# A change to a kernel

A Trainium2 kernel in raw Bass. Each change is traced through the code before it is run; then its result is given, and at the end why.

## The inputs

The reference program's inputs, by name, type and shape:

~~~text
x: float32 [6250, 256]
src: int32 [200000]
dst: int32 [200000]
edge_weight: float32 [200000]
node_vec: float32 [6250]
L0_gnn_gat_w: float32 [256, 256]
L0_gnn_gat_a_src: float32 [4, 64]
L0_gnn_gat_a_tgt: float32 [4, 64]
L0_gnn_gat_b: float32 [256]
L0_gnn_ln_local_g: float32 [256]
L0_gnn_ln_local_b: float32 [256]
L0_gnn_ln_global_g: float32 [256]
L0_gnn_ln_global_b: float32 [256]
L0_gnn_ln2_g: float32 [256]
L0_gnn_ln2_b: float32 [256]
L0_gnn_in_proj_w: float32 [512, 256]
L0_gnn_conv_w: float32 [256, 4]
L0_gnn_conv_b: float32 [256]
L0_gnn_x_proj_w: float32 [48, 256]
L0_gnn_dt_proj_w: float32 [256, 16]
L0_gnn_dt_proj_b: float32 [256]
L0_gnn_A_log: float32 [256, 16]
L0_gnn_D_param: float32 [256]
L0_gnn_out_proj_w: float32 [256, 256]
L0_gnn_wl: float32 [256, 256]
L0_gnn_wg: float32 [256, 256]
L0_gnn_ff1_w: float32 [512, 256]
L0_gnn_ff1_b: float32 [512]
L0_gnn_ff2_w: float32 [256, 512]
L0_gnn_ff2_b: float32 [256]
L0_ffn_Wg: float32 [256, 8]
L0_ffn_bg: float32 [8]
L0_ffn_W1: float32 [8, 256, 512]
L0_ffn_b1: float32 [8, 512]
L0_ffn_W2: float32 [8, 512, 256]
L0_ffn_b2: float32 [8, 256]
~~~

## The kernel

This version passes the check below. Parts that the changes do not touch are left out, as marked.

~~~python
from contextlib import ExitStack
import numpy as np
import concourse.bass as bass
from concourse import mybir
ALU = mybir.AluOpType
ACT = mybir.ActivationFunctionType
F32 = mybir.dt.float32
BF16 = mybir.dt.bfloat16
I32 = mybir.dt.int32
AX_X = mybir.AxisListType.X
RMAX = bass.bass_isa.ReduceOp.max
P = 128
N, D, E = 6250, 256, 200000
NT = -(-N // P)
NP = NT * P
LAST = N - (NT - 1) * P
TG = 7
KD = D // P
NH, FO = 4, 64
ROW = D + NH
SC = 512
NJ = SC // P
ES = -(-E // SC)
NQ = ES + NT - 1
QT = 4
EC = QT * P - (NT - 1)
GU = 4
SRC_HI, SRC_LO = NP // FO, FO
DC = 1564
DB = 34
NS, DR, CONV = 16, 16, 4
TC, RB = 224, 112
TS = TC // RB
# ... lines 34 to 37 left out
NE, HID = 8, 512
HT = HID // P
TOP = 2
RX = D + 1
PR = 2 * P
# ... lines 43 to 50 stand in the diff
def apart(eng, passed):
    eng.sem_inc(passed, 1)
def from_one(nc, *sems):
    for x in sems:
        nc.gpsimd.sem_inc(x, 1)
    nc.all_engine_barrier()
def from_sixteen(sp, w, dram, *sems):
    for n, x in enumerate(sems):
        sp.dma_start(dram["spare"][n], w["iota"][0:16, 0:16]).then_inc(x, 16)
    for x in sems:
        sp.wait_ge(x, 16)
class Slot:
    def __init__(self, i, n):
        self.i, self.n, self.number = i, n, i * BODY + n
    def __add__(self, slots):
        return Slot(self.i, self.n + slots)
    def __sub__(self, slots):
        return Slot(self.i, self.n - slots)
    def of(self, length):
        return self.i * (BODY // length) + self.n // length
class Steps:
    def __init__(self, eng, sem, i=0, per=0, first=1):
        self.eng, self.sem, self.i, self.per, self.n, self.first = eng, sem, i, per, 0, first
    def __call__(self, ins, wait=True):
        self.n += 1
        ins.then_inc(self.sem, 1)
# ... lines 77 to 79 left out
    def wait(self):
        self.eng.wait_ge(self.sem, self.first + self.i * self.per + self.n)
    def end(self):
        assert self.n == self.per, (self.sem, self.n, self.per)
def build(nc, a, out):
    ctx = ExitStack()
    with ctx:
        def keep(name, shape, dt=F32):
            return ctx.enter_context(nc.sbuf_tensor(name, shape, dt))
        held = []
        def sem(name):
            held.append(nc.alloc_semaphore(name=name))
            return held[-1]
        def stage(run, *more):
            run(nc, sem, w, *more)
# ... lines 95 to 98 left out
        w = {
            "iota": keep("iota", [P, 512]), "part": keep("part", [P, 1]), "ident": keep("ident", [P, P]),
            "before": keep("before", [P, P]), "ones": keep("ones", [P, P]),
            "score": keep("score", [P, NT, 2 * NH]),
            "rank": keep("rank", [P, NT], I32), "eps": keep("eps", [P, 1]),
        }
# ... lines 105 to 110 stand in the diff
            "routed_x": nc.dram_tensor("routed_x", [(NE * CAP + 1) * PR, RX], F32).ap(),
            "spare": nc.dram_tensor("spare", [TG, 16, 16], F32).ap(),
            "out": out,
        }
        stage(constants)
        with nc.sbuf_tensor("XN", [P, NT, D], F32) as XN:
            w.update(XN=XN)
            stage(project, a, dram)
# ... lines 119 to 125 stand in the diff
                    nc.sbuf_tensor("taken", [P, NE], F32) as taken, nc.sbuf_tensor("plan", [1, 2, EP], I32) as plan_of:
                w.update(W2=W2, taken=taken, plan=plan_of)
                stage(nodes, a, dram)
                stage(plan, dram)
                stage(experts, a, dram)
def constants(nc, sem, w):
    drawn, step = sem("iota_drawn"), sem("const_step")
    from_one(nc, drawn, step)
    with nc.sbuf_tensor("iota_i", [P, 512], I32) as iota_i, nc.sbuf_tensor("part_i", [P, 1], I32) as part_i, \
            nc.Block() as block:
        @block.gpsimd
        def _(pool):
            nc.gpsimd.iota(iota_i[:], pattern=[[1, 512]], base=0, channel_multiplier=0).then_inc(drawn, 1)
            nc.gpsimd.iota(part_i[:], pattern=[[1, 1]], base=0, channel_multiplier=1).then_inc(drawn, 1)
# ... lines 140 to 143 left out
            done(nc.vector.tensor_copy(w["iota"][:], iota_i[:]))
            done(nc.vector.tensor_copy(w["part"][:], part_i[:]))
            done(nc.vector.memset(w["ones"][:], 1.0))
            done(nc.vector.memset(w["eps"][:], EPS))
            done(nc.vector.tensor_scalar(w["ident"][:], w["iota"][:, 0:P], w["part"][:, 0:1], None, ALU.is_equal))
            done(nc.vector.tensor_scalar(w["before"][:], w["iota"][:, 0:P], w["part"][:, 0:1], None, ALU.is_lt))
def project(nc, sem, w, a, dram):
    loaded = [sem(f"x_loaded{j}") for j in range(TG)]
    w_loaded, scaled, stats, root = sem("gat_w_loaded"), sem("x_scaled"), sem("x_stats"), sem("x_root")
    turned, turned_sb, rows, rows_sb = sem("xn_turned"), sem("xn_turned_sb"), sem("proj_rows"), sem("proj_rows_sb")
    stored = [sem(f"table_stored{j}") for j in range(TG)]
    passed = sem("passed")
    wv, wv_sb, eps_set, kept = sem("score_weights"), sem("score_weights_sb"), sem("eps_set1"), sem("score_kept")
    with ExitStack() as ctx:
        sb = lambda n, s, t=F32: ctx.enter_context(nc.sbuf_tensor(n, s, t))
        ps = lambda n, s: ctx.enter_context(nc.psum_tensor(n, s, F32))
# ... lines 160 to 164 left out
        pT = [ps(f"px_pt{b}", [P, KD, P]) for b in range(2)]
# ... lines 166 to 172 left out
        def _(sp):
# ... lines 174 to 176 left out
            with sp.Fori(0, NT // TG) as i:
                for j in range(TG):
                    sp.wait_ge(scaled, 1 + i * TG)
# ... lines 180 to 211 left out
                nc.vector.tensor_copy(w["score"][:, bass.ds(i * TG, TG), :], TR[:, :, D:]).then_inc(kept, 1)
# ... lines 213 to 224 left out
        def _(pe):
# ... lines 226 to 232 left out
            with pe.Fori(0, NT // TG) as i:
                def turn(j):
                    pe.wait_ge(scaled, 1 + i * TG + j + 1)
                    pe.wait_ge(turned_sb, 1 + i * TG + max(j - 1, 0))
                    for k in range(KD):
                        mm = nc.tensor.transpose(pT[j % 2][:, k, :], XS[:, j, k * P:(k + 1) * P], w["ident"][:])
                    mm.then_inc(turned, 1)
# ... lines 240 to 261 left out
def degrees(nc, sem, w, a, dram):
    loaded, split, hot, hot_used, keyed, stored = (sem(f"deg_{n}") for n in (
        "loaded", "split", "hot", "hot_used", "keyed", "stored"))
    with ExitStack() as ctx:
        sb = lambda n, s, t=F32: ctx.enter_context(nc.sbuf_tensor(n, s, t))
        src, hi_i, lo_i = sb("dg_src", [P, DC], I32), sb("dg_hi", [P, DC], I32), sb("dg_lo", [P, DC], I32)
        hi, lo, iota = sb("dg_hif", [P, DC], BF16), sb("dg_lof", [P, DC], BF16), sb("dg_iota", [P, P], BF16)
# ... lines 269 to 288 left out
            done(nc.vector.tensor_copy(iota[:], w["iota"][:, 0:P]))
# ... lines 290 to 314 left out
def ranks(nc, sem, w, a, dram):
    loaded, turned, part, placed, stored, kept, blank, below, summed, one = (sem(f"rank_{n}") for n in (
        "loaded", "turned", "part", "placed", "stored", "kept", "blank", "below", "summed", "one"))
    with ExitStack() as ctx:
        sb = lambda n, s, t=F32: ctx.enter_context(nc.sbuf_tensor(n, s, t))
        KB, KC, less = sb("rk_kb", [P, NP]), sb("rk_kc", [P, NT]), sb("rk_less", [P, 2, NP], BF16)
        KR, pK = sb("rk_kr", [NT, P]), ctx.enter_context(nc.psum_tensor("rk_pk", [P, NT], F32))
        same, R, RF = sb("rk_same", [P, 2, P]), sb("rk_r", [P, NT, 3]), sb("rk_rf", [P, NT])
        ONE, after, ALL = sb("rk_one", [P, 1], BF16), sb("rk_after", [P, P]), sb("rk_all", [P, NT])
        pC = ctx.enter_context(nc.psum_tensor("rk_pc", [P, NT], F32))
        Z, ZR = sb("rk_blank", [RB, 2 * TS, D]), sb("rk_blank_row", [P, 2, RX])
# ... lines 326 to 338 left out
        def _(pe):
            pe.wait_ge(loaded, 32)
            nc.tensor.transpose(pK[:], KR[:], w["ident"][0:NT, 0:NT]).then_inc(turned, 1)
            pe.wait_ge(one, 2)
            nc.tensor.matmul(pC[:], less[:, 0, 0:P], less[:, 0, 0:NT], start=True, stop=False, skip_group_check=True)
            for t in range(1, NT):
# ... lines 345 to 348 left out
                mm.then_inc(summed, 1)
        @block.vector
        def _(dve):
            done = Steps(dve, part)
            nc.vector.memset(Z[:], 0.0).then_inc(blank, 1)
            nc.vector.memset(ZR[:, :, 0:D], 0.0).then_inc(blank, 1)
            for r in range(2):
                nc.vector.tensor_scalar(ZR[:, r, D:], w["part"][:], float(NP + r * P), None, ALU.add).then_inc(blank, 1)
            nc.vector.memset(R[:, 0, 0:1], 0.0)
            dve.wait_ge(loaded, 32)
            dve.wait_ge(turned, 1 + 1)
# ... lines 360 to 362 left out
            done(nc.vector.tensor_scalar(after[:], w["before"][:], -1.0, 1.0, ALU.mult, ALU.add))
            for t in range(NT):
                k = KC[:, t:t + 1]
                if t:
                    if t >= 2:
                        dve.wait_ge(summed, max(t - 2, 1))
# ... lines 369 to 372 left out
                done(nc.vector.scalar_tensor_tensor(same[:, 0], KB[:, t * P:(t + 1) * P], k, w["before"][:], ALU.is_le,
                                                    ALU.mult, accum_out=R[:, t, 1:2]), wait=False)
# ... lines 375 to 377 left out
            dve.wait_ge(below, NT - 1)
            done(nc.vector.tensor_reduce(RF[:], R[:], AX_X, ALU.add))
            done(nc.vector.tensor_scalar(ALL[:], w["iota"][:, 0:NT], -float(P), float(P * (NT - 1)), ALU.mult, ALU.add))
            done(nc.vector.tensor_tensor(RF[:], RF[:], ALL[:], ALU.add))
            dve.wait_ge(summed, NT - 1)
# ... lines 383 to 385 left out
        def _(pool):
            pool.wait_ge(placed, 1 + 1)
            for t in range(NT):
                pool.indirect_dma_start(
                    out=dram["sorted_x"], in_=w["XN"][:, t, :], in_offset=None,
                    out_offset=bass.IndirectOffsetOnAxis(ap=w["rank"][:, t:t + 1], axis=0)).then_inc(stored, 16)
            pool.wait_ge(stored, 16 * NT)
# ... lines 393 to 406 stand in the diff
        B = NT - 1
        VI, VF, TH = sb("pt_vi", [B, ES], I32), sb("pt_vf", [B, ES]), sb("pt_th", [B, 2])
        LE, BK, AT = sb("pt_le", [B, ES]), sb("pt_bk", [B, 1]), sb("pt_at", [B, 1])
        GE = sb("pt_ge", [B, QT * P])
# ... lines 411 to 416 stand in the diff
        from_one(nc, step, below, turned, picked, most, copied)
        block = ctx.enter_context(nc.Block())
        score, TSC = w["score"], w["tile_score"]
# ... lines 420 to 425 stand in the diff
            done(nc.vector.tensor_reduce(top[:], score[:, :, 0:NH].rearrange("p t h -> p h t"), AX_X, ALU.max))
            dve.wait_ge(loaded, 16)
            done(nc.vector.tensor_copy(VF[:], VI[:]))
            done(nc.vector.tensor_scalar(TH[:, 0:1], w["part"][0:B, 0:1], float(P), float(P), ALU.mult, ALU.add))
            done(nc.vector.tensor_scalar(LE[:], VF[:], TH[:, 0:1], 0.0, ALU.is_lt, ALU.add, accum_out=BK[:]))
            done(nc.vector.tensor_tensor(AT[:], BK[:], w["part"][0:B, 0:1], ALU.add))
            nc.vector.tensor_scalar(GE[:], w["iota"][0:B, :], AT[:, 0:1], None, ALU.is_gt).then_inc(below, 1)
            dve.wait_ge(turned, 1 + 1)
            done(nc.vector.tensor_copy(tile_of[:], pRow[:]))
            done(nc.vector.tensor_scalar(KC[:], pCol[:], -float(P), None, ALU.mult), wait=False)
            for t in range(QT):
                done(nc.vector.tensor_scalar(QC[:, t:t + 1], w["part"][:], float(t * P), None, ALU.add), wait=False)
            done.wait()
            done(nc.vector.tensor_tensor(CC[:], QC[:], pCol[:], ALU.subtract))
# ... lines 440 to 464 stand in the diff
            nc.tensor.matmul(pRow[:], w["ones"][0:B, 0:1], GE[:], start=True, stop=True)
            for t in range(QT):
                mm = nc.tensor.matmul(pCol[:, t:t + 1], GE[:, t * P:(t + 1) * P], w["ones"][0:B, 0:1], start=True,
# ... lines 468 to 478 stand in the diff
            pool.wait_ge(step, 1 + 1)
            nc.gpsimd.partition_all_reduce(top_all[:], top[:], P, RMAX).then_inc(most, 1)
            pool.wait_ge(picked, 1 + 1)
            for t in range(QT):
                for s_, name in ((0, "src"), (1, "dst")):
# ... lines 484 to 503 stand in the diff
        WO, CW, CB = sb("mb_wo", [P, KD, D]), sb("mb_cw", [P, KD, CONV]), sb("mb_cb", [P, KD])
        DTB, DP, A = sb("mb_dtb", [P, KD]), sb("mb_dp", [P, KD]), sb("mb_a", [P, KD, NS])
        AE, SEL = sb("mb_ae", [P, KD, NS]), sb("mb_sel", [3 * 2 * NS, 2 * NS, P], BF16)
        X, XT, XR = sb("mb_x", [RB, TS, D]), sb("mb_xt", [P, KD, TC]), sb("mb_xr", [P, KD, CONV - 1 + TC])
        XC, SZ, DT, U = (sb(f"mb_{n}", [P, 2, KD, TC]) for n in ("xc", "sz", "dt", "u"))
        CV, V, EX, LN, T1 = (sb(f"mb_{n}", [P, KD, TC]) for n in ("cv", "v", "ex", "ln", "t1"))
        MASK = sb("mb_mask", [P, KD, TC], I32)
        PARTS, MID = sb("mb_parts", [3 * 2 * NS, 2, TC], BF16), sb("mb_mid", [2 * NS, TC], BF16)
        REST = sb("mb_rest", [2 * NS, TC])
        DTR = sb("mb_dtr", [BX, TC])
# ... lines 514 to 520 stand in the diff
        ACC = w["ACC"]
        xs = dram["sorted_x"].rearrange("(c r p) d -> c p r d", p=RB, r=TS)
        ys = dram["sorted_y"].rearrange("(c r p) d -> c p r d", p=RB, r=TS)
        block = ctx.enter_context(nc.Block())
        early = lambda v, least: isinstance(v, int) and v < least
# ... lines 526 to 532 left out
        def _(pool):
            half = BODY // 2
            def fill(i, h):
                nc.gpsimd.tensor_copy(IX[:, h], srcT[:, bass.ds(i * BODY + h * half, half), :]).then_inc(s["index"], 1)
            def slot(S):
                b, q, h = S.n % (2 * GU), S.number, S.n // half
                if not early(q, 2 * GU):
                    pool.wait_ge(s["summed"], q - 2 * GU + 1)
# ... lines 541 to 545 left out
                if S.n % half == 0:
                    pool.wait_ge(s["index"], S.i * 2 + h + 1)
# ... lines 548 to 559 left out
        def _(sp):
            fold = lambda n: a[n].rearrange("(k p) n -> p k n", p=P)
            for dst, name in ((WI, "in_proj_wT"), (WP, "x_proj_wT"), (WO, "out_proj_wT"), (CW, "conv_w"), (A, "A_log")):
                sp.dma_start(dst[:], fold(name)).then_inc(s["weights"], 16)
            sp.dma_start(WD[2 * NS:, :], a["dt_proj_wT"]).then_inc(s["weights"], 16)
            for dst, name in ((CB, "conv_b"), (DTB, "dt_proj_b"), (DP, "D_param")):
                sp.dma_start(dst[:], a[name]).then_inc(s["weights"], 16)
            def load(c):
                if not early(c, 1):
                    sp.wait_ge(s["xT"], c)
                at = xs[bass.ds(c, 1)].rearrange("o p r d -> p (o r) d")
                sp.dma_start(X[:], at).then_inc(s["x"], 16)
# ... lines 572 to 583 stand in the diff
            store(NC - 1)
            sp.wait_ge(s["stored"], 16 * NC)
        @block.vector
        def _(dve):
            nc.vector.memset(ACC[:], 0.0).then_inc(s["cleared"], 1)
            nc.vector.memset(EM[:], -3e38).then_inc(s["cleared"], 1)
            for b in range(3):
                q = slice(b * 2 * NS, (b + 1) * 2 * NS)
                nc.vector.tensor_tensor(
# ... lines 593 to 628 stand in the diff
            def scale(p):
                q, n = p.number, p.n
                g, at = n // GU % 2, slice(n % GU * NJ, (n % GU + 1) * NJ)
                dve.wait_ge(s["weight"], p.of(GU) + 1)
                rows = G[g][:, at, 0:D].rearrange("p j (h f) -> p j h f", h=NH)
                nc.vector.tensor_tensor(rows, rows, G[g][:, at, D:].unsqueeze(3).to_broadcast([P, NJ, NH, FO]),
                                        ALU.mult).then_inc(s["scaled"], 1)
            def add(p):
                q = p.number
                k = dve.value_load(tile_of[0:1, bass.ds(q, 1)], min_val=0, max_val=NT - 1)
                at = ACC[:, bass.ds(k, 1), :].rearrange("p o d -> p (o d)")
# ... lines 640 to 646 stand in the diff
                if not early(m, 2):
                    dve.wait_ge(s["h"], (m - 1) * KD)
                nc.vector.tensor_tensor(dB[:, n % 2], U[:, n // NS % 2], pBC[n % 2][:, 0, :].unsqueeze(1).to_broadcast([P, KD, TC]),
                                        ALU.mult).then_inc(s["dB"], 1)
            def scan(p, k):
                m, n = p.number, p.n
                if k == 0:
                    dve.wait_ge(s["dB"], m + 1)
                    dve.wait_ge(s["dA"], m + 1)
                    if not early(m, 2):
                        dve.wait_ge(s["h0"], m - 1)
                nc.vector.tensor_tensor_scan(H[:, n % 2, k, :], dA[:, n % 2, k, :], dB[:, n % 2, k, :],
                                             H0[:, k, n % NS:n % NS + 1], ALU.mult, ALU.add).then_inc(s["h"], 1)
            def read_out(p):
                m, n = p.number, p.n
                dve.wait_ge(s["h"], (m + 1) * KD)
                if not early(m, 2):
# ... lines 664 to 670 stand in the diff
                elif at in (6, 7):
                    dve.wait_ge(s["in_sb"], c + 1)
                    for t in ((0, 1) if at == 6 else (2, 3)):
                        for k in range(KD):
# ... lines 675 to 682 left out
                elif at == 10:
# ... lines 684 to 687 left out
                    nc.vector.tensor_copy(MID[:], REST[:]).then_inc(s["bx_mid"], 1)
                elif at == 11:
                    dve.wait_ge(s["bx_mid"], c + 1)
                    nc.vector.tensor_tensor(PARTS[4 * NS:, b, :], REST[:], MID[:], ALU.subtract).then_inc(s["bx_lo"], 1)
# ... lines 692 to 725 left out
                nc.vector.tensor_tensor(Y[:], Y[:], SZ[:, b], ALU.mult).then_inc(s["gated"], 1)
            def slot(S, last=False):
                n, c = S.n, S.of(NS)
# ... lines 729 to 760 stand in the diff
            run(dve, slot)
            slot(Slot(0, SLOTS), last=True)
            add(Slot(0, SLOTS - 2))
            add(Slot(0, SLOTS - 1))
            give_out(NC - 1, (NC - 1) % 2)
            dve.wait_ge(s["added"], SLOTS)
            nc.vector.tensor_reduce(top[:], EM[:].rearrange("p c h -> p h c"), AX_X, ALU.max).then_inc(s["top"], 1)
            dve.wait_ge(s["all"], 1)
        @block.scalar
# ... lines 770 to 781 stand in the diff
                    act.wait_ge(s["h"], (m - 1) * KD)
                for k in range(KD):
                    ins = nc.scalar.activation(dA[:, n % 2, k, :], DT[:, n // NS % 2, k, :], ACT.Exp,
                                               scale=A[:, k, n % NS:n % NS + 1])
                ins.then_inc(s["dA"], 1)
            def prepare(c, b, at):
                if at == 3:
                    act.wait_ge(s["xT"], c + 1)
                    nc.scalar.copy(XT[:], wide(pM[0])).then_inc(s["xT_sb"], 1)
                elif at == 5:
                    act.wait_ge(s["history"], c + 1)
                    act.wait_ge(s["in"], c + 1)
                    nc.scalar.copy(XR[:, :, CONV - 1:], wide(pM[1])).then_inc(s["in_sb"], 1)
# ... lines 795 to 802 left out
                elif at == 10:
                    act.wait_ge(s["bx"], c + 1)
                    nc.scalar.copy(PARTS[0:2 * NS, b, :], pM[1][0:2 * NS, 0:TC]).then_inc(s["bx_hi"], 1)
                    act.wait_ge(s["bx_rest"], c + 1)
                    nc.scalar.copy(DTR[2 * NS:, :], pM[1][2 * NS:BX, 0:TC]).then_inc(s["dt_row"], 1)
                    act.wait_ge(s["bx_mid"], c + 1)
                    nc.scalar.copy(PARTS[2 * NS:4 * NS, b, :], MID[:]).then_inc(s["bx_mid_sb"], 1)
                elif at == 11:
# ... lines 811 to 815 left out
                    nc.scalar.activation(LN[:], V[:], ACT.Abs).then_inc(s["abs"], 1)
                    act.wait_ge(s["abs"], c + 1)
                    nc.scalar.activation(EX[:], LN[:], ACT.Exp, scale=-1.0).then_inc(s["e"], 1)
                elif at == 12:
                    act.wait_ge(s["e"], c + 1)
                    nc.scalar.activation(LN[:], EX[:], ACT.Ln, bias=1.0).then_inc(s["ln"], 1)
                elif at == 14:
                    act.wait_ge(s["dt"], c + 1)
            def give_out(c, at):
                if at == 3:
                    act.wait_ge(s["o"], c + 1)
                    nc.scalar.copy(O[:], wide(pM[1])).then_inc(s["o_sb"], 1)
                elif at == 5:
                    act.wait_ge(s["oT"], c + 1)
                    if not early(c, 1):
                        act.wait_ge(s["stored"], c * 16)
                    nc.scalar.copy(OR[:], pM[0][0:RB, :].rearrange("p (r d) -> p r d", r=TS)).then_inc(s["oT_sb"], 1)
# ... lines 833 to 839 stand in the diff
                if not early(c, 1):
# ... lines 841 to 848 stand in the diff
            run(act, slot)
            give_out(NC - 1, 3)
            give_out(NC - 1, 5)
# ... lines 852 to 884 stand in the diff
                m, n = p.number, p.n
                if n % NS == 0:
                    pe.wait_ge(s["bx_mid_sb"], p.of(NS) + 1)
                    pe.wait_ge(s["bx_lo"], p.of(NS) + 1)
# ... lines 889 to 894 left out
            def sum_up(p):
                m, n = p.number, p.n
                pe.wait_ge(s["hc"], m + 1)
                if n % NS == 0 and not early(m, NS):
                    pe.wait_ge(s["skip"], p.of(NS) * KD)
                nc.tensor.matmul(pY[:], w["ident"][:], HC[:, n % 2], start=n % NS == 0,
                                 stop=n % NS == NS - 1).then_inc(s["y"], 1)
# ... lines 902 to 940 left out
            def give_out(c, at):
# ... lines 942 to 946 left out
                elif at == 4:
                    pe.wait_ge(s["o_sb"], c + 1)
                    pe.wait_ge(s["xT_sb"], c + 3)
                    for r in range(TS):
                        for k in range(KD):
                            mm = nc.tensor.transpose(pM[0][0:RB, r * D + k * P:r * D + (k + 1) * P],
                                                     O[:, k, r * RB:(r + 1) * RB], w["ident"][:])
                    mm.then_inc(s["oT"], 1)
# ... lines 955 to 962 stand in the diff
                if not early(S.number, 2):
                    gather_sums(S - 2)
# ... lines 965 to 974 stand in the diff
            run(pe, slot)
            sum_up(Slot(0, SLOTS - 1))
            gather_sums(Slot(0, SLOTS - 2))
            gather_sums(Slot(0, SLOTS - 1))
# ... lines 979 to 986 left out
def nodes(nc, sem, w, a, dram):
    s = {n: sem(f"nd_{n}") for n in (
# ... lines 989 to 993 left out
    with ExitStack() as ctx:
        sb = lambda n, s_, t=F32: ctx.enter_context(nc.sbuf_tensor(n, s_, t))
        ps = lambda n, s_: ctx.enter_context(nc.psum_tensor(n, s_, F32))
# ... lines 997 to 1004 left out
        Y = [sb(f"nd_y{b}", [P, TG, D]) for b in range(2)]
# ... lines 1006 to 1008 left out
        X = sb("nd_x", [P, TG, D])
# ... lines 1010 to 1014 left out
        RS, NB = [sb(f"nd_rs{n}", [P, TG]) for n in range(4)], [sb(f"nd_nb{n}", [P, TG]) for n in range(4)]
# ... lines 1016 to 1020 left out
        pT = [ps(f"nd_pt{b}", [P, 4 * P]) for b in range(2)]
        pG = [ps(f"nd_pg{b}", [P, 512]) for b in range(3)]
        pB = [ps(f"nd_pb{b}", [P, 2, D]) for b in range(2)]
        pS = ps("nd_ps", [P, 512])
# ... lines 1025 to 1027 left out
        rows = lambda t, i: t.rearrange("(g j p) d -> g p j d", p=P, j=TG)[i]
# ... lines 1029 to 1128 left out
                nc.vector.tensor_tensor(U[:], U[:], E[:], ALU.add).then_inc(s["added"], 1)
# ... lines 1130 to 1198 left out
                nc.vector.tensor_scalar(U2[i % 2][:, :, D], IDS[:], float(i * GW), None, ALU.add).then_inc(s["id"], 1)
# ... lines 1200 to 1229 left out
            did(nc.vector.tensor_scalar(PRI[:], w["iota"][:, 0:NE], -1.0, float(NE), ALU.mult, ALU.add), wait=False)
            did(nc.vector.tensor_scalar(IDS[:], w["iota"][:, 0:TG], float(P), w["part"][:, 0:1], ALU.mult, ALU.add), wait=False)
# ... lines 1232 to 1234 left out
            did(nc.vector.tensor_scalar(BM[:], w["before"][:], -1.0, None, ALU.add), wait=False)
# ... lines 1236 to 1275 left out
        def _(act):
            def turn_in(i, part):
                for c, (k, src, t) in enumerate(chunks):
# ... lines 1279 to 1286 left out
                    nc.scalar.activation((HLT, HAT)[src][:, k, t * 512:t * 512 + n], pT[u % 2][:, 0:n], ACT.Identity,
                                         bias=b[:, k:k + 1], scale=g[:, k:k + 1]).then_inc(s["turned_sb"], 1)
# ... lines 1289 to 1303 left out
            def second_norm(i, u):
# ... lines 1305 to 1307 left out
                for j in pairs[u]:
                    ins = nc.scalar.activation(U2[i % 2][:, j, 0:D], X[:, j, :], ACT.Identity, bias=NB[3][:, j:j + 1],
                                               scale=RS[3][:, j:j + 1])
# ... lines 1311 to 1320 left out
            def global_norm(i):
                wait(act, "global_stats", i + 1)
                for j in range(TG):
                    ins = nc.scalar.activation(Y[i % 2][:, j, :], Y[i % 2][:, j, :], ACT.Identity, bias=NB[1][:, j:j + 1],
                                               scale=RS[1][:, j:j + 1])
# ... lines 1326 to 1330 left out
            def out_norm(i):
                root(2, slice(0, TG), "out_var", i + 1, "out_root")
                wait(act, "out_stats", i + 1)
                for j in range(TG):
                    ins = nc.scalar.activation(V[:, j, :], V[:, j, :], ACT.Identity, bias=NB[2][:, j:j + 1],
                                               scale=RS[2][:, j:j + 1])
# ... lines 1337 to 1341 left out
            nc.scalar.activation(SL[:], w["tile_score"][:, :, NH:2 * NH], ACT.Exp, bias=M1[:, 0:1], scale=-1.0
                                 ).then_inc(s["slack"], 1)
# ... lines 1344 to 1379 left out
        def _(pe):
# ... lines 1381 to 1444 left out
                        mm = nc.tensor.transpose(pT[n % 2][:, at:at + P], U2[i % 2][:, j, k * P:(k + 1) * P], w["ident"][:])
                mm.then_inc(s["turned"], 1)
            def score(i, u):
# ... lines 1448 to 1487 left out
def plan(nc, sem, w, dram):
    step, blank, ends, stored = sem("pl_step"), sem("pl_blank"), sem("pl_ends"), sem("pl_stored")
    with ExitStack() as ctx:
        sb = lambda n, s, t=F32: ctx.enter_context(nc.sbuf_tensor(n, s, t))
        Z = sb("pl_blank_row", [P, 2, RX])
# ... lines 1493 to 1504 left out
                nc.vector.tensor_scalar(Z[:, r, D:], w["part"][:], float(NP + r * P), None, ALU.add).then_inc(blank, 1)
            done(nc.vector.tensor_scalar(J[:], w["iota"][0:1, 0:CAP], float(PR), None, ALU.mult), wait=False)
            done(nc.vector.scalar_tensor_tensor(CNT[:], w["iota"][0:1, 0:NE], -float(CAP * PR), taken, ALU.mult, ALU.add))
# ... lines 1508 to 1515 left out
            done(nc.vector.scalar_tensor_tensor(BK[:], EO[:], float(CAP), w["iota"][0:1, 0:EP], ALU.mult, ALU.add))
# ... lines 1517 to 1529 left out
def experts(nc, sem, w, a, dram):
    s = {n: sem(f"ex_{n}") for n in ("xT", "xT_sb", "h", "gelu", "y", "y_sb", "noted", "node", "passed", "b2", "asked")}
    loaded, weights = [sem(f"ex_loaded{b}") for b in range(2)], [sem(f"ex_weights{b}") for b in range(2)]
    stored = [sem(f"ex_stored{b}") for b in range(2)]
    with ExitStack() as ctx:
        sb = lambda n, s_, t=F32: ctx.enter_context(nc.sbuf_tensor(n, s_, t))
        ps = lambda n, s_: [ctx.enter_context(nc.psum_tensor(f"{n}{b}", s_, F32)) for b in range(2)]
        X, XT = sb("ex_x", [P, 2, 2, RX]), sb("ex_xt", [P, 2, KD, PR])
        B2 = sb("ex_b2", [P, NE, D])
        W1, B1 = sb("ex_w1", [P, 2, KD, HID]), sb("ex_b1", [P, 2, HT])
        G, Y = sb("ex_g", [P, 2, HT, PR]), sb("ex_y", [P, 2, 2, D])
        NODE, TO = sb("ex_node", [P, 2, 2]), sb("ex_to", [P, 2, 2], I32)
        pX, pH, pY = ps("ex_px", [P, KD, PR]), ps("ex_ph", [P, HT, PR]), ps("ex_py", [P, 2, D])
# ... lines 1543 to 1589 left out
                        mm = nc.tensor.transpose(pX[b][:, k, r * P:(r + 1) * P], X[:, b, r, k * P:(k + 1) * P], w["ident"][:])
# ... lines 1591 to 1687 left out
def layout(i):
# ... lines 1689 to 1691 left out
    dst = np.concatenate([f(i["dst"]), np.full(pad_e, NP - 1, np.int32)])
# ... lines 1693 to 1730 left out
~~~

## The check

Each version is built for the chip and then run in the instruction-level simulator with its race detector on. The run must end, and the outputs must be finite and agree with the reference within bounds. A version can fail by a data race, a semaphore race, a deadlock, NaN or inf, wrong values, a read of memory that it has not written, or a refusal by the build. The simulator fills memory that was never written with NaN and refuses most reads of bytes that still belong to an earlier tile.

## Change 1, to the kernel above

~~~diff
--- before.py
+++ after.py
@@ -43,8 +43,9 @@
 EP = TOP * NT // 2 + NE - 1
 EP += EP % 2
 CAP = -(-(NP + PR) // PR)
-BIG = 1e30
+BIG = 2.0 ** 100
 EPS = 1e-5
+SPREAD = 3 * 2 * NH + 1
 NG = NT // TG
 GW = TG * P
 HW = GW // 2
@@ -105,6 +106,7 @@
         dram = {
             "table": nc.dram_tensor("table", [NP, ROW], F32).ap(),
             "degree": nc.dram_tensor("degree_keys", [NP], F32).ap(),
+            "dst_rows": nc.dram_tensor("dst_rows", [QT * P, SC], BF16).ap(),
             "xn": nc.dram_tensor("xn", [NP, D], F32).ap(),
             "sorted_x": nc.dram_tensor("sorted_x", [NP + 2 * TC, D], F32).ap(),
             "sorted_y": nc.dram_tensor("sorted_y", [NP, D], F32).ap(),
@@ -119,7 +121,7 @@
             stage(degrees, a, dram)
             stage(ranks, a, dram)
         with nc.sbuf_tensor("ACC", [P, NT, ROW], F32) as ACC, nc.sbuf_tensor("emax", [P, NH], F32) as emax, \
-                nc.sbuf_tensor("tile_score", [P, NT, 3 * NH], F32) as tile_score:
+                nc.sbuf_tensor("tile_score", [P, NT, 2 * NH], F32) as tile_score:
             w.update(ACC=ACC, emax=emax, tile_score=tile_score)
             stage(layers, a, dram)
             with nc.sbuf_tensor("W2", [P, NE, HT, D], F32) as W2, \
@@ -393,14 +395,14 @@
 def layers(nc, sem, w, a, dram):
     with ExitStack() as ctx:
         sb = lambda n, s, t=F32: ctx.enter_context(nc.sbuf_tensor(n, s, t))
-        srcT, dstT = sb("eg_src", [P, QT * P, NJ], I32), sb("eg_dst", [P, QT * P, NJ])
+        srcT, parts = sb("eg_src", [P, QT * P, NJ], I32), sb("eg_parts", [P, NT, SPREAD], BF16)
         tile_of = sb("eg_tile", [1, QT * P], I32)
-        pair_tables(nc, sem, w, a, srcT, dstT, tile_of)
-        both_loops(nc, sem, w, a, dram, srcT, dstT, tile_of)
-def pair_tables(nc, sem, w, a, srcT, dstT, tile_of):
+        pair_tables(nc, sem, w, a, dram, srcT, parts, tile_of)
+        both_loops(nc, sem, w, a, dram, srcT, parts, tile_of)
+def pair_tables(nc, sem, w, a, dram, srcT, parts, tile_of):
     loaded, step, below, turned, gathered, picked, most = (sem(f"pt_{n}") for n in (
         "loaded", "step", "below", "turned", "gathered", "picked", "most"))
-    copied = sem("pt_copied")
+    copied, rowed, stored = sem("pt_copied"), sem("pt_rowed"), sem("pt_stored")
     with ExitStack() as ctx:
         sb = lambda n, s, t=F32: ctx.enter_context(nc.sbuf_tensor(n, s, t))
         ps = lambda n, s: ctx.enter_context(nc.psum_tensor(n, s, F32))
@@ -411,6 +413,7 @@
         KC, CC, CI = sb("pt_kc", [P, QT]), sb("pt_cc", [P, QT]), sb("pt_ci", [P, QT], I32)
         QC = sb("pt_qc", [P, QT])
         GI, GF = sb("pt_gi", [P, 2, QT, SC], I32), sb("pt_gf", [P, 2, QT, SC])
+        DR_, REST = sb("pt_rows", [P, QT, SC], BF16), sb("pt_rest", [P, NT, 2 * NH])
         top, top_all = sb("pt_top", [P, NH]), sb("pt_topa", [P, NH])
         pRow, pCol = ps("pt_prow", [1, QT * P]), ps("pt_pcol", [P, QT])
         pT = [ps(f"pt_pt{b}", [P, NJ, P]) for b in range(4)]
@@ -420,6 +423,9 @@
         @block.sync
         def _(sp):
             sp.dma_start(VI[:], a["last_dst"].partition_broadcast(B)).then_inc(loaded, 16)
+            sp.wait_ge(rowed, QT)
+            sp.dma_start(dram["dst_rows"].rearrange("(t p) e -> p t e", p=P), DR_[:]).then_inc(stored, 16)
+            sp.wait_ge(stored, 16)
         @block.vector
         def _(dve):
             done = Steps(dve, step)
@@ -440,25 +446,27 @@
             nc.vector.tensor_copy(CI[:], CC[:]).then_inc(picked, 1)
             dve.wait_ge(most, 1 + 1)
             done(nc.vector.tensor_copy(TSC[:, :, 0:NH], score[:, :, NH:]), wait=False)
-            done(nc.vector.tensor_tensor(TSC[:, :, 2 * NH:], score[:, :, NH:],
+            done(nc.vector.tensor_tensor(REST[:, :, 0:NH], score[:, :, NH:],
                                          top_all[:].unsqueeze(1).to_broadcast([P, NT, NH]), ALU.add))
-            done(nc.vector.scalar_tensor_tensor(TSC[:, :, NH:2 * NH], TSC[:, :, 2 * NH:], 0.2, TSC[:, :, 2 * NH:],
+            done(nc.vector.scalar_tensor_tensor(TSC[:, :, NH:], REST[:, :, 0:NH], 0.2, REST[:, :, 0:NH],
                                                 ALU.mult, ALU.max))
-            done(nc.vector.memset(TSC[:, :, 2 * NH:], BIG))
-            done(nc.vector.tensor_scalar(TSC[:, NT - 1, 2 * NH:], w["part"][:].to_broadcast([P, NH]), float(LAST), BIG,
-                                         ALU.is_lt, ALU.mult))
+            done(nc.vector.tensor_copy(parts[:, :, 0:2 * NH], TSC[:]))
+            done(nc.vector.tensor_tensor(REST[:], TSC[:], parts[:, :, 0:2 * NH], ALU.subtract))
+            done(nc.vector.tensor_copy(parts[:, :, 2 * NH:4 * NH], REST[:]))
+            done(nc.vector.tensor_tensor(REST[:], REST[:], parts[:, :, 2 * NH:4 * NH], ALU.subtract))
+            done(nc.vector.tensor_copy(parts[:, :, 4 * NH:6 * NH], REST[:]))
+            done(nc.vector.memset(parts[:, :, 6 * NH:], BIG))
+            done(nc.vector.tensor_scalar(parts[:, NT - 1, 6 * NH:], w["part"][:], float(LAST), BIG, ALU.is_lt, ALU.mult))
             for t in range(QT):
                 dve.wait_ge(gathered, 2 * 16 * (QT))
                 done(nc.vector.tensor_copy(GF[:, 0, t, :], GI[:, 0, t, :]), wait=False)
                 done(nc.vector.tensor_copy(GF[:, 1, t, :], GI[:, 1, t, :]))
-                done(nc.vector.tensor_scalar(GF[:, 1, t, :], GF[:, 1, t, :], KC[:, t:t + 1], None, ALU.add))
+                nc.vector.tensor_scalar(DR_[:, t, :], GF[:, 1, t, :], KC[:, t:t + 1], None, ALU.add).then_inc(rowed, 1)
             nc.vector.tensor_copy(TH[:, 1:2], TH[:, 0:1]).then_inc(copied, 1)
             for t in range(QT):
-                for s_, dst in ((0, srcT), (1, dstT)):
-                    m = 2 * t + s_
-                    dve.wait_ge(turned, 1 + 2 + m)
-                    nc.vector.tensor_copy(dst[:, t * P:(t + 1) * P, :].rearrange("p q j -> p j q"),
-                                          pT[m % 4][:]).then_inc(copied, 1)
+                dve.wait_ge(turned, 1 + 2 + t)
+                nc.vector.tensor_copy(srcT[:, t * P:(t + 1) * P, :].rearrange("p q j -> p j q"), pT[t % 4][:]
+                                      ).then_inc(copied, 1)
         @block.tensor
         def _(pe):
             pe.wait_ge(below, 1 + 1)
@@ -468,11 +476,9 @@
                                       stop=True, skip_group_check=True)
             mm.then_inc(turned, 1)
             pe.wait_ge(copied, 1 + 1)
-            for m in range(2 * QT):
-                if m >= 4:
-                    pe.wait_ge(copied, 1 + m - 2)
+            for t in range(QT):
                 for j in range(NJ):
-                    mm = nc.tensor.transpose(pT[m % 4][:, j, :], GF[:, m % 2, m // 2, j * P:(j + 1) * P], w["ident"][:])
+                    mm = nc.tensor.transpose(pT[t % 4][:, j, :], GF[:, 0, t, j * P:(j + 1) * P], w["ident"][:])
                 mm.then_inc(turned, 1)
         @block.gpsimd
         def _(pool):
@@ -484,20 +490,23 @@
                     pool.indirect_dma_start(
                         out=GI[:, s_, t, :], out_offset=None, in_=a[name].rearrange("(c e) -> c e", e=SC),
                         in_offset=bass.IndirectOffsetOnAxis(ap=CI[:, t:t + 1], axis=0)).then_inc(gathered, 16)
-def both_loops(nc, sem, w, a, dram, srcT, dstT, tile_of):
+def both_loops(nc, sem, w, a, dram, srcT, parts, tile_of):
     s = {n: sem(f"fl_{n}") for n in (
-        "cleared", "index", "hot", "turned", "turned_sb", "spread", "logit", "shifted", "weight", "scaled", "summed",
+        "cleared", "index", "dst", "away", "hot", "turned", "turned_sb", "spread", "logit", "shifted", "weight", "scaled", "summed",
         "added", "top", "all", "passed",
         "weights", "set", "rate", "x", "xT", "xT_sb", "in", "in_sb", "z_in", "z_sb", "history", "tap", "conv", "xc",
         "bx", "bx_hi", "bx_rest", "bx_mid", "bx_mid_sb", "bx_lo", "dt_row", "dt_in", "v", "abs", "e", "ln", "series",
         "dt", "u", "BC", "dA", "dB", "h", "h0", "hc", "y", "skip", "gated", "o", "o_sb", "oT", "oT_sb", "stored")}
     gathered = [sem(f"fl_gathered{g}") for g in range(2 * GU)]
+    brought = [sem(f"fl_dst{g}") for g in range(4)]
     with ExitStack() as ctx:
         sb = lambda n, s_, t=F32: ctx.enter_context(nc.sbuf_tensor(n, s_, t))
         ps = lambda n, s_: ctx.enter_context(nc.psum_tensor(n, s_, F32))
         IX = sb("el_ix", [P, 2, BODY // 2, NJ], I32)
         G = [sb(f"el_g{g}", [P, GU * NJ, ROW]) for g in range(2)]
-        OH, OHT = sb("el_oh", [P, 2 * GU, NJ, P]), sb("el_oht", [P, 2, NJ, P])
+        OH, OHT = sb("el_oh", [P, 2 * GU, NJ, P]), sb("el_oht", [P, 2, SC], BF16)
+        DST, AWAY = sb("el_dst", [P, 4, SC], BF16), sb("el_away", [P, SC], BF16)
+        LESS, I16, S8 = sb("el_less", [P, 1]), sb("el_ident", [P, P], BF16), sb("el_s8", [P, GU * NJ, 2 * NH])
         Z, L, DM, Q, EM = (sb(f"el_{n}", [P, GU * NJ, NH]) for n in ("z", "l", "dm", "q", "em"))
         top = sb("el_top", [P, NH])
         WI, WP, WD = sb("mb_wi", [P, KD, 2 * D]), sb("mb_wp", [P, KD, BX]), sb("mb_wd", [BX, D])
@@ -514,7 +523,9 @@
         dA, dB, H, HC = (sb(f"mb_{n}", [P, 2, KD, TC]) for n in ("dA", "dB", "h", "hc"))
         H0 = sb("mb_h0", [P, KD, NS])
         Y, O, OR = sb("mb_y", [P, KD, TC]), sb("mb_o", [P, KD, TC]), sb("mb_or", [RB, TS, D])
-        pT, pX, pS = ps("fl_pt", [P, NJ, P]), ps("fl_px", [P, GU * NJ, 3 * NH]), ps("fl_ps", [P, ROW])
+        pT = ctx.enter_context(nc.psum_tensor("fl_pt", [P, 2 * NJ, P], BF16))[:, 0:NJ, :]
+        pX, pS = ps("fl_px", [P, 512]), ps("fl_ps", [P, 512])[:, 0:ROW]
+        pX = pX[:, 0:GU * NJ * SPREAD].rearrange("p (c s) -> p c s", s=SPREAD)
         pBC = [ps(f"fl_pbc{b}", [P, 2, TC]) for b in range(2)]
         pY, pM = ps("fl_py", [P, KD, TC]), [ps(f"fl_pm{b}", [P, 512]) for b in range(2)]
         wide = lambda t: t[:, 0:KD * TC].rearrange("p (k t) -> p k t", k=KD)
@@ -572,12 +583,20 @@
             def store(c):
                 sp.wait_ge(s["oT_sb"], c + 1)
                 sp.dma_start(ys[bass.ds(c, 1)].rearrange("o p r d -> p (o r) d"), OR[:]).then_inc(s["stored"], 16)
+            def rows(p):
+                if not early(p.number, 4):
+                    sp.wait_ge(s["away"], p.number - 3)
+                sp.dma_start(DST[:, p.n % 4, :], dram["dst_rows"][bass.ds(p.number, 1), :].rearrange("o e -> (o e)"
+                             ).partition_broadcast(P)).then_inc(brought[p.n % 4], 16)
             def slot(S):
                 c, at = S.of(NS), S.n % NS
+                rows(S + 4)
                 if at == 2:
                     load(c + 2)
                 if at == 6 and not early(c, 1):
                     store(c - 1)
+            for u in range(4):
+                rows(Slot(0, u))
             load(0)
             load(1)
             run(sp, slot)
@@ -593,36 +612,34 @@
                     SEL[q], w["part"][q, 0:1].unsqueeze(2).to_broadcast([2 * NS, 2 * NS, P]),
                     w["iota"][q, q].unsqueeze(2).to_broadcast([2 * NS, 2 * NS, P]), ALU.is_equal).then_inc(s["set"], 1)
             nc.vector.memset(H0[:], 0.0).then_inc(s["set"], 1)
+            nc.vector.tensor_scalar(LESS[:], w["part"][:], -1.0, None, ALU.mult).then_inc(s["set"], 1)
+            nc.vector.tensor_copy(I16[:], w["ident"][:]).then_inc(s["set"], 1)
             nc.vector.memset(XR[:], 0.0).then_inc(s["set"], 1)
             dve.wait_ge(s["rate"], 1)
             nc.vector.tensor_scalar(A[:], AE[:], -1.0, None, ALU.mult).then_inc(s["set"], 1)
             dve.wait_ge(s["cleared"], 2)
-            dve.wait_ge(s["set"], 6)
-            def hot(p):
-                q, n = p.number, p.n
-                if not early(q, 2 * GU):
-                    dve.wait_ge(s["summed"], q - 2 * GU + 1)
-                nc.vector.tensor_tensor(
-                    OH[:, n % (2 * GU)], w["iota"][:, 0:P].unsqueeze(1).to_broadcast([P, NJ, P]),
-                    dstT[:, bass.ds(q, 1), :].rearrange("p o j -> p (o j)").unsqueeze(2).to_broadcast([P, NJ, P]),
-                    ALU.is_equal).then_inc(s["hot"], 1)
+            dve.wait_ge(s["set"], 8)
             def logits(p):
                 q, n = p.number, p.n
                 g, grp = n // GU % 2, p.of(GU)
                 dve.wait_ge(s["spread"], q + GU)
                 for u in range(GU):
                     dve.wait_ge(gathered[g * GU + u], p.of(2 * GU) * 16 * NJ + 16 * NJ)
-                nc.vector.tensor_tensor(Z[:], G[g][:, :, D:], pX[:, :, 0:NH], ALU.add).then_inc(s["logit"], 1)
+                nc.vector.tensor_reduce(S8[:], pX[:, :, 0:6 * NH].rearrange("p c (s v) -> p c v s", v=2 * NH), AX_X, ALU.add
+                                        ).then_inc(s["logit"], 1)
                 yield
-                dve.wait_ge(s["logit"], grp * 4 + 1)
+                dve.wait_ge(s["logit"], grp * 5 + 1)
+                nc.vector.tensor_tensor(Z[:], G[g][:, :, D:], S8[:, :, 0:NH], ALU.add).then_inc(s["logit"], 1)
+                yield
+                dve.wait_ge(s["logit"], grp * 5 + 2)
                 nc.vector.scalar_tensor_tensor(L[:], Z[:], 0.2, Z[:], ALU.mult, ALU.max).then_inc(s["logit"], 1)
                 yield
-                dve.wait_ge(s["logit"], grp * 4 + 2)
-                nc.vector.tensor_tensor(DM[:], L[:], pX[:, :, NH:2 * NH], ALU.subtract).then_inc(s["logit"], 1)
-                nc.vector.scalar_tensor_tensor(Q[:], pX[:, :, 2 * NH:], -BIG, L[:], ALU.add, ALU.add
-                                               ).then_inc(s["logit"], 1)
+                dve.wait_ge(s["logit"], grp * 5 + 3)
+                nc.vector.tensor_tensor(DM[:], L[:], S8[:, :, NH:], ALU.subtract).then_inc(s["logit"], 1)
+                nc.vector.scalar_tensor_tensor(Q[:], pX[:, :, 6 * NH:].to_broadcast([P, GU * NJ, NH]), -BIG, L[:], ALU.add,
+                                               ALU.add).then_inc(s["logit"], 1)
                 yield
-                dve.wait_ge(s["logit"], grp * 4 + 4)
+                dve.wait_ge(s["logit"], grp * 5 + 5)
                 nc.vector.tensor_scalar(DM[:], DM[:], 0.0, None, ALU.min).then_inc(s["shifted"], 1)
                 nc.vector.tensor_tensor(EM[:], EM[:], Q[:], ALU.max)
                 yield
@@ -640,7 +657,7 @@
                 if not early(q, 1):
                     dve.wait_ge(s["added"], q)
                 dve.wait_ge(s["summed"], q + 1)
-                nc.vector.tensor_tensor(at, at, pS[:], ALU.add).then_inc(s["added"], 1)
+                nc.vector.tensor_tensor(at, at, pS, ALU.add).then_inc(s["added"], 1)
             def inflow(p):
                 m, n = p.number, p.n
                 dve.wait_ge(s["BC"], m + 1)
@@ -664,7 +681,6 @@
                     dve.wait_ge(s["y"], m - 1)
                 nc.vector.tensor_tensor(HC[:, n % 2], H[:, n % 2], pBC[n % 2][:, 1, :].unsqueeze(1).to_broadcast([P, KD, TC]),
                                         ALU.mult).then_inc(s["hc"], 1)
-                nc.vector.tensor_copy(H0[:, :, n % NS], H[:, n % 2, :, TC - 1]).then_inc(s["h0"], 1)
             def prepare(c, b, at):
                 if at == 5:
                     nc.vector.tensor_copy(XR[:, :, 0:CONV - 1], XR[:, :, TC:TC + CONV - 1]).then_inc(s["history"], 1)
@@ -729,32 +745,29 @@
                 at, b = n % NS, n // NS % 2
                 if at == 1 and not early(c, 1) and not last:
                     give_out(c - 1, 1 - b)
-                if not last:
-                    hot(S + GU)
                 if not early(S.number, 1):
                     read_out(S - 1)
-                parts = logits(S) if n % GU == 0 and not last else None
-                if parts:
-                    next(parts)
+                steps = logits(S) if n % GU == 0 and not last else None
+                if steps:
+                    next(steps)
                 if not last:
                     scan(S, 0)
-                if parts:
-                    next(parts)
+                if steps:
+                    next(steps)
                 if not last:
                     scan(S, 1)
-                if parts:
-                    next(parts)
+                if steps:
+                    next(steps)
                 if not early(S.number, 3):
                     add(S - 3)
-                if parts:
-                    next(parts)
+                if steps:
+                    next(steps)
+                    next(steps)
                 if not early(S.number, 1):
                     scale(S - 1)
                 if not last:
                     prepare(c + 1, 1 - b, at)
                     inflow(S + 1)
-            for u in range(GU):
-                hot(Slot(0, u))
             for at in range(NS):
                 prepare(0, 0, at)
             inflow(Slot(0, 0))
@@ -770,12 +783,27 @@
         def _(act):
             act.wait_ge(s["weights"], 144)
             nc.scalar.activation(AE[:], A[:], ACT.Exp).then_inc(s["rate"], 1)
+            def one_hot(p):
+                q, n = p.number, p.n
+                act.wait_ge(brought[n % 4], p.of(4) * 16 + 16)
+                if not early(q, 1):
+                    act.wait_ge(s["hot"], q)
+                nc.scalar.activation(AWAY[:], DST[:, n % 4, :], ACT.Abs, bias=LESS[:, 0:1]).then_inc(s["away"], 1)
+                if not early(q, 2):
+                    act.wait_ge(s["turned"], q - 1)
+                    act.wait_ge(s["spread"], q - 1)
+                act.wait_ge(s["away"], q + 1)
+                nc.scalar.activation(OHT[:, n % 2, :], AWAY[:], ACT.Relu, bias=1.0, scale=-1.0).then_inc(s["hot"], 1)
             def keep_turned(p):
                 q, n = p.number, p.n
                 act.wait_ge(s["turned"], q + 1)
-                if not early(q, 2):
-                    act.wait_ge(s["spread"], q - 1)
-                nc.scalar.copy(OHT[:, n % 2], pT[:]).then_inc(s["turned_sb"], 1)
+                if not early(q, 2 * GU):
+                    act.wait_ge(s["summed"], q - 2 * GU + 1)
+                nc.scalar.copy(OH[:, n % (2 * GU)], pT).then_inc(s["turned_sb"], 1)
+            def keep_last(p):
+                m, n = p.number, p.n
+                act.wait_ge(s["h"], (m + 1) * KD)
+                nc.scalar.copy(H0[:, :, n % NS], H[:, n % 2, :, TC - 1]).then_inc(s["h0"], 1)
             def decay(p):
                 m, n = p.number, p.n
                 if not early(m, 2):
@@ -833,7 +861,10 @@
             def slot(S):
                 n, c = S.n, S.of(NS)
                 at, b = n % NS, n // NS % 2
-                keep_turned(S + GU)
+                if not early(S.number, 1):
+                    keep_last(S - 1)
+                one_hot(S + GU)
+                keep_turned(S + (GU - 1))
                 if n % GU == 0:
                     act.wait_ge(s["shifted"], S.of(GU) + 1)
                     nc.scalar.activation(G[n // GU % 2][:, :, D:], DM[:], ACT.Exp).then_inc(s["weight"], 1)
@@ -841,8 +872,10 @@
                     give_out(c - 1, at)
                 prepare(c + 1, 1 - b, at)
                 decay(S + 1)
-            for u in range(GU):
-                keep_turned(Slot(0, u))
+            one_hot(Slot(0, 0))
+            for u in range(1, GU):
+                one_hot(Slot(0, u))
+                keep_turned(Slot(0, u - 1))
             for at in range(NS):
                 prepare(0, 0, at)
             decay(Slot(0, 0))
@@ -852,33 +885,34 @@
         @block.tensor
         def _(pe):
             pe.wait_ge(s["weights"], 144)
-            pe.wait_ge(s["set"], 6)
+            pe.wait_ge(s["set"], 8)
             def turn(p):
                 q, n = p.number, p.n
                 pe.wait_ge(s["hot"], q + 1)
                 if not early(q, 1):
                     pe.wait_ge(s["turned_sb"], q)
                 for j in range(NJ):
-                    mm = nc.tensor.transpose(pT[:, j, :], OH[:, n % (2 * GU), j, :], w["ident"][:])
+                    mm = nc.tensor.transpose(pT[:, j, :], OHT[:, n % 2, j * P:(j + 1) * P], I16[:])
                 mm.then_inc(s["turned"], 1)
             def spread(p):
                 q, n = p.number, p.n
-                pe.wait_ge(s["turned_sb"], q + 1)
+                pe.wait_ge(s["hot"], q + 1)
                 if n % GU == 0 and not early(q, GU):
-                    pe.wait_ge(s["logit"], p.of(GU) * 4)
+                    pe.wait_ge(s["logit"], p.of(GU) * 5)
                 k = pe.value_load(tile_of[0:1, bass.ds(q, 1)], min_val=0, max_val=NT - 1)
                 for j in range(NJ):
-                    mm = nc.tensor.matmul(pX[:, n % GU * NJ + j, :], OHT[:, n % 2, j, :],
-                                          w["tile_score"][:, bass.ds(k, 1), :].rearrange("p o c -> p (o c)"),
+                    mm = nc.tensor.matmul(pX[:, n % GU * NJ + j, :], OHT[:, n % 2, j * P:(j + 1) * P],
+                                          parts[:, bass.ds(k, 1), :].rearrange("p o c -> p (o c)"),
                                           start=True, stop=True, skip_group_check=True)
                 mm.then_inc(s["spread"], 1)
             def gather_sums(p):
                 q, n = p.number, p.n
                 pe.wait_ge(s["scaled"], q + 1)
+                pe.wait_ge(s["turned_sb"], q + 1)
                 if not early(q, 1):
                     pe.wait_ge(s["added"], q)
                 for j in range(NJ):
-                    mm = nc.tensor.matmul(pS[:], OH[:, n % (2 * GU), j, :], G[n // GU % 2][:, n % GU * NJ + j, :],
+                    mm = nc.tensor.matmul(pS, OH[:, n % (2 * GU), j, :], G[n // GU % 2][:, n % GU * NJ + j, :],
                                           start=j == 0, stop=j == NJ - 1)
                 mm.then_inc(s["summed"], 1)
             def copies(p):
@@ -955,8 +989,8 @@
             def slot(S):
                 n, c = S.n, S.of(NS)
                 at, b = n % NS, n // NS % 2
+                turn(S + (GU - 1))
                 spread(S + (GU - 1))
-                turn(S + GU)
                 copies(S + 1)
                 if not early(S.number, 1):
                     sum_up(S - 1)
@@ -965,10 +999,9 @@
                 if not early(c, 1):
                     give_out(c - 1, at)
                 prepare(c + 1, 1 - b, at)
-            turn(Slot(0, 0))
-            for u in range(1, GU):
+            for u in range(GU - 1):
                 turn(Slot(0, u))
-                spread(Slot(0, u - 1))
+                spread(Slot(0, u))
             for at in range(NS):
                 prepare(0, 0, at)
             copies(Slot(0, 0))
~~~

### Trace

1. The diff, in order.
- Constants: `BIG` becomes 2**100; `SPREAD` = 25 is new.
- DRAM `dst_rows` [512, 512] BF16 is new; `tile_score` shrinks to 2*NH columns.
- `layers`: `dstT` goes, `parts` [P, 49, 25] BF16 comes.
- `pair_tables`: new `DR_`, `REST`, semaphores `rowed`, `stored`; a store on SP; three BF16 parts of the scores; only `src` is transposed.
- `both_loops`: semaphores `dst` (never used), `away`, `brought[4]`; buffers `DST`, `AWAY`, `LESS`, `I16`, `S8`; `OHT` BF16; `pT` BF16; `pX`, `pS` at 512 columns.
- SP gains `rows`; VectorE loses `hot` and gains `LESS`, `I16`, a reduce in `logits`; the `h0` copy moves to ScalarE.
- ScalarE gains `one_hot`, `keep_last`; `keep_turned` writes `OH`. PE transposes `OHT`, spreads `parts`, and waits `set` 8.

2. Constants and values. 2**100 is exact in BF16, so BIG - BIG + L gives L, and an edge outside the tile gives about -1.27e30. The row `dst - 128*tile` is exact in BF16 for 0..127. Can rounding carry an outside value inside? Values from 128 up stay at or above 128 and negatives stay negative, so `AWAY` is 0 only on a match and `Relu(1 - AWAY)` is 1 or 0. Three BF16 parts recover about 24 bits of each score. Values hold.

3. `pair_tables` counts. `turned` starts at 1 and becomes 2 after `pCol`; block t=0 brings 3, and VectorE waits `1 + 2 + t` = 3; t=3 waits 6 and meets 6. `copied` starts at 1; PE waits 2, which only the `TH` copy can supply, since the later increments need PE's transposes. With four `pT` banks and four blocks no reuse arises, so the removed `copied` wait had nothing left to guard. `rowed` starts at 0, gets four increments, and SP waits 4 before reading `DR_`; `stored` 16 is waited before the block ends. `REST` and `parts` steps each wait through `done`. Closed.

4. Shapes and banks. `pT` is 8*128*2 = 2048 bytes, one bank; `pX` uses 16*25 = 400 of 512 columns; `pS` 260. The tensors are pT, pX, pS, two pBC, pY, two pM: eight banks. The PE transpose has BF16 in and out, as the Trainium skill's PSUM page requires (input dtype written uncast). Spread pairs BF16 with BF16; `gather_sums` keeps F32 with F32. SBUF shrinks: 8192 and 2048 bytes go, while about 8.3 KiB of small tensors come and 784 bytes leave `tile_score`.

5. `logits`. The increments per group are reduce 1, Z 2, L 3, DM and Q 4 and 5; the waits are +1, +2, +3, +5. There are five yields and five `next` calls. `spread` at the next group's first slot waits `grp * 5`, which includes Q, the last reader of `pX`. Group 0 gives 5, group 1 gives 10. Closed.

6. `DST` and `OHT` rings. `rows(4)` waits `away` 1, meaning `one_hot(0)` has read slot 0. `one_hot(4)` waits `brought[0]` >= 1*16+16 = 32. `one_hot(2)` waits `turned` 1 and `spread` 1, so both readers of `OHT[:, 0]` from q=0 have ended. `AWAY` is single, and `hot >= q` orders its reuse. `keep_turned(8)` waits `summed` 1 before it overwrites `OH[:, 0]`, and `gather_sums` now waits `turned_sb`.

7. Deadlock at the start? ScalarE runs oh0, oh1, kt0, oh2, kt1, oh3, kt2; PE runs turn0, spread0, turn1, spread1, turn2, spread2. turn1 needs kt0, which needs only turn0; oh2 needs spread0; oh3 needs spread1. SP issues four `rows` before `load(1)` can block. In slot 0, `one_hot(4)` needs spread 3, already met, and turn(3) needs hot 4. In a middle slot S, SP's `rows(S + 4)` needs `away` S+1, from ScalarE's slot S-4. PE's body of `prepare` is left out. No cycle appears in the printed lines.

8. `h0` on ScalarE. `keep_last(m)` waits `h >= (m+1)*KD`, so both scans have read `H0`; scan(m) waits `h0 >= m-1`, so `keep_last(m-2)` has read `H[:, n%2]`. `HC` of m-2 reads the same `H` on VectorE itself, ahead of `inflow(m)`, whose `dB` increment scan(m) waits for. The last `keep_last` is missing, but nothing reads that value.

9. New SBUF constants: who writes them before the first read? `I16` is read by PE in `turn`, after `pe.wait_ge(s["set"], 8)`; the increments are three SEL, H0, LESS, I16, XR, A: eight. `LESS` is written by VectorE: `nc.vector.tensor_scalar(LESS[:], w["part"][:], -1.0, None, ALU.mult).then_inc(s["set"], 1)`. It is read by ScalarE: `nc.scalar.activation(AWAY[:], DST[:, n % 4, :], ACT.Abs, bias=LESS[:, 0:1])`.

10. Does ScalarE wait for that write? Its stream opens with `act.wait_ge(s["weights"], 144)`, the `AE` activation, then function definitions, then `one_hot(Slot(0, 0))`. For q=0 the only wait before the Abs is `act.wait_ge(brought[n % 4], p.of(4) * 16 + 16)`, that is brought[0] >= 16. Both semaphores come from SP's DMAs. Could SP carry an order from VectorE? SP issues the weights and `rows(0..3)` with no wait at all, as `early(p.number, 4)` holds. VectorE's only link here runs the other way: it waits `rate` from ScalarE. `set` is waited by VectorE and PE only.

11. Later reads of `LESS` gain a chain: `one_hot(2)` waits `turned`, which follows PE's `set` 8. The reads at q=0 and q=1 have none: `one_hot(1)` waits only brought[1] and hot 1. So two bias reads are unordered against the write. Timing does not help: VectorE first clears `ACC`, 49*260 = 12740 elements per partition, about 13 µs at one element per cycle by the skill's memset note, before it reaches `LESS`, while ScalarE needs only the weight DMAs and one row.

12. Weighing. The counts, banks, rings and value algebra close. The unordered `LESS` read exists on every schedule, and the race detector should name it. Since the early read may also meet stale or unwritten bytes, an unwritten-read report or NaN is the second possibility. The forecast is a data race on `LESS` between VectorE's write and ScalarE's first `one_hot`.

Verdict before the run: it fails with a data race (chance of passing: 5 in 100).

### Result

The version read memory that it had not written, or went out of bounds.

~~~text
RuntimeError: Attempt to read data for sbuf tensor el_less (id: 81) accessed memory that's uninitialized
~~~

## Trying a fix

Steps 10 and 11 found this fault: `el_less` is `LESS`, whose write counts on `set`, a semaphore ScalarE never waits for. The repair makes ScalarE wait for all eight increments, after the `AE` activation that VectorE's eighth one needs through `rate`.

~~~diff
--- before.py
+++ after.py
@@ -873,4 +873,5 @@
                 prepare(c + 1, 1 - b, at)
                 decay(S + 1)
+            act.wait_ge(s["set"], 8)
             one_hot(Slot(0, 0))
             for u in range(1, GU):
~~~

Every `one_hot` now follows the write of `LESS`. The count of eight leaves no uncounted increment, and `rate` is raised before the new wait, so VectorE can reach eight and no cycle arises. The printed start-up chains stay closed. The main risk is a second fault that this early stop hid, such as an order around `H` or `H0` after `keep_last` moved, or something in a left-out line. Chance of passing: 77 in 100.

The patched version passed the check.

The run confirms that the order against `LESS` was missing; the patched version was not run on a chip. The patch cures the fault. For `LESS` alone the fifth `set` increment would do, so 8 also orders the first two `one_hot` calls after the rest of the set-up. "never waits for" holds of the printed ScalarE lines; some are left out.

## Why change 1 failed

A read of another engine's data needs a wait that follows the write. The rule comes from the code. Before the change VectorE built the one-hot rows itself, and ScalarE's first work there, `keep_turned(Slot(0, 0))`, waited `turned` behind PE's `set` wait. A chip would be harmed too: the Trainium skill's architecture page calls engines independent and unsynchronised access a real hazard. An early bias would be old SBUF contents, giving wrong one-hot rows (not run).

The trace in hindsight. Steps 9 to 11 reached the right pair of lines; step 12 chose the wrong kind of failure. It called the missing order "a data race on `LESS`" and put an unwritten read second. Step 11 had already shown why the order should be reversed: the clearing of `ACC` comes before the write, while ScalarE needs only weight DMAs and one row. `LESS` is a new tensor with a single write, and the check refuses a read of unwritten memory, so the read that arrives first is refused there. That the race detector would report earlier was assumed.

Step 11 also gives a wrong reason: "`one_hot(2)` waits `turned`". That wait stands after the Abs that reads `LESS`. The protection from q=2 on is `keep_turned(Slot(0, 0))`, issued earlier on ScalarE.

Step 4's "about 8.3 KiB" is 8342 bytes (2450 + 4096 + 1024 + 4 + 256 + 512), about 8.1 KiB; nothing turns on it.

To carry over. When work moves to an engine that did not wait for the set-up semaphore, check each constant that it reads for a wait, direct or through other engines, that stands before the read and can pass only after the write. If the constant is written once and the reader plainly arrives before that write, expect the unwritten-read refusal rather than a race report.
